# Adapter–expert product jobs and the first pair's attention: schedule of the last set-up matmuls, their PSUM banks and the wait that closes them

A Trainium2 kernel in raw Bass, reviewed for correctness before it was run.

## The reference

~~~python
import numpy as np
import jax
import jax.numpy as jnp
def _softmax(x, axis=-1):
    return jax.nn.softmax(x, axis=axis)
def _gelu(x):
    return jax.nn.gelu(x, approximate=True)
def _silu(x):
    return jax.nn.silu(x)
def _sigmoid(x):
    return jax.nn.sigmoid(x)
def _layernorm(x, axis=-1, eps=1e-05):
    m = jnp.mean(x, axis=axis, keepdims=True)
    v = jnp.var(x, axis=axis, keepdims=True)
    return (x - m) / jnp.sqrt(v + eps)
def _scatter_add(tgt, idx, src, axis=0):
    return tgt.at[idx].add(src)
def _segment_sum(src, seg, n):
    return jax.ops.segment_sum(src, seg, n)
kernel_name = 'mk_adaln_attn_ffn_d1_seqx_r8_74b6df'
def setup_inputs(seed: int=0):
    np.random.seed(seed)
    _w = jnp.asarray
    def _rec_inputs():
        import jax
        import jax.numpy as jnp
        _rk = jax.random.key(seed)
        x = -0.000125 + 0.9999 * jax.random.normal(jax.random.fold_in(_rk, 1), (8, 128, 512), jnp.float32)
        _lenS = 128 - jax.random.randint(jax.random.fold_in(_rk, 7), (8,), 0, max(1, 128 // 4) + 1, jnp.int32)
        _lenS2 = 128 - jax.random.randint(jax.random.fold_in(_rk, 8), (8,), 0, max(1, 128 // 4) + 1, jnp.int32)
        itok_B_14_62 = jax.random.randint(jax.random.fold_in(_rk, 11), (8,), 14, 63, jnp.int32)
        itok_B_3_7 = jax.random.randint(jax.random.fold_in(_rk, 12), (8,), 3, 8, jnp.int32)
        return (x, itok_B_14_62, itok_B_3_7)
    x, itok_B_14_62, itok_B_3_7 = _rec_inputs()
    def _L0_cond_setup():
        import jax, jax.numpy as jnp
        import numpy as np
        B, S, D_IN, D_OUT = (4, 256, 512, 512)
        L, R = (64, 16)
        LORA_ALPHA = 32
        LORA_SCALING = LORA_ALPHA / R
        key = jax.random.key(seed)
        k = jax.random.split(key, 6)
        return {'X': jax.random.normal(k[0], (B, S, D_IN), dtype=jnp.float32), 'W': jax.random.normal(k[1], (D_OUT, D_IN), dtype=jnp.float32) * (1.0 / np.sqrt(D_IN)), 'b': jax.random.normal(k[2], (D_OUT,), dtype=jnp.float32), 'lora_A': jax.random.normal(k[3], (L, D_IN, R), dtype=jnp.float32) * (1.0 / np.sqrt(D_IN)), 'lora_B': jax.random.normal(k[4], (L, D_OUT, R), dtype=jnp.float32) * (1.0 / np.sqrt(D_OUT)), 'lora_ids': jax.random.randint(k[5], (B,), 0, L, dtype=jnp.int64)}
    _L0_cond_all = _L0_cond_setup()
    _L0_cond_in = {k: v for k, v in _L0_cond_all.items() if k in ('W', 'b', 'lora_A', 'lora_B')}
    del _L0_cond_all
    def _L0_attn_setup():
        import jax, jax.numpy as jnp
        import numpy as np
        B, T, D = (1, 256, 512)
        H, G = (32, 8)
        HD = D // H
        REP = H // G
        KV_DIM = 2 * HD * G
        key = jax.random.key(seed)
        k0, k1, k2, k3 = jax.random.split(key, 4)
        x = jax.random.normal(k0, (B, T, D), dtype=jnp.float32)
        Wq = jax.random.normal(k1, (D, D), dtype=jnp.float32) * 0.02
        Wkv = jax.random.normal(k2, (D, KV_DIM), dtype=jnp.float32) * 0.02
        Wo = jax.random.normal(k3, (D, D), dtype=jnp.float32) * 0.02
        bo = jnp.zeros((D,), dtype=jnp.float32)
        return {'x': x, 'Wq': Wq, 'Wkv': Wkv, 'Wo': Wo, 'bo': bo}
    _L0_attn_all = _L0_attn_setup()
    _L0_attn_in = {k: v for k, v in _L0_attn_all.items() if k in ('Wq', 'Wkv', 'Wo', 'bo')}
    del _L0_attn_all
    def _L0_cond2_setup():
        import jax, jax.numpy as jnp
        import numpy as np
        RANK = 16
        ALPHA = 16.0
        SCALING = ALPHA / RANK
        N_ADAPTERS = 8
        IN_F = 512
        OUT_F = 512
        BATCH = 4
        SEQ = 256
        key = jax.random.key(seed)
        kx, ka, kb, ki = jax.random.split(key, 4)
        x = jax.random.normal(kx, (BATCH, SEQ, IN_F), dtype=jnp.float32)
        A = jax.random.normal(ka, (N_ADAPTERS, OUT_F, RANK), dtype=jnp.float32) * 0.02
        B = jax.random.normal(kb, (N_ADAPTERS, RANK, IN_F), dtype=jnp.float32) * 0.02
        adapter_ids = jax.random.randint(ki, (BATCH,), 0, N_ADAPTERS, dtype=jnp.int32)
        return {'x': x, 'A': A, 'B': B, 'adapter_ids': adapter_ids}
    _L0_cond2_all = _L0_cond2_setup()
    _L0_cond2_in = {k: v for k, v in _L0_cond2_all.items() if k in ('A', 'B')}
    del _L0_cond2_all
    def _L0_ffn_setup():
        import jax, jax.numpy as jnp
        import numpy as np
        BATCH, SEQ, D = (2, 256, 512)
        K, TOPK, RANK = (64, 16, 16)
        ALPHA = 32.0
        SCALING = ALPHA / RANK
        key = jax.random.key(seed)
        k1, k2, k3, k4 = jax.random.split(key, 4)
        x = jax.random.normal(k1, (BATCH, SEQ, D), dtype=jnp.float32)
        A = jax.random.normal(k2, (K, RANK, D), dtype=jnp.float32) * 0.02
        B = jax.random.normal(k3, (K, D, RANK), dtype=jnp.float32) * 0.02
        Wr = jax.random.normal(k4, (K, D), dtype=jnp.float32) * 0.02
        return {'x': x, 'A': A, 'B': B, 'Wr': Wr}
    _L0_ffn_all = _L0_ffn_setup()
    _L0_ffn_in = {k: v for k, v in _L0_ffn_all.items() if k in ('A', 'B', 'Wr')}
    del _L0_ffn_all
    return {'x': x, 'itok_B_14_62': itok_B_14_62, 'itok_B_3_7': itok_B_3_7, 'L0_cond_W': _L0_cond_in['W'], 'L0_cond_b': _L0_cond_in['b'], 'L0_cond_lora_A': _L0_cond_in['lora_A'], 'L0_cond_lora_B': _L0_cond_in['lora_B'], 'L0_attn_Wq': _L0_attn_in['Wq'], 'L0_attn_Wkv': _L0_attn_in['Wkv'], 'L0_attn_Wo': _L0_attn_in['Wo'], 'L0_attn_bo': _L0_attn_in['bo'], 'L0_cond2_A': _L0_cond2_in['A'], 'L0_cond2_B': _L0_cond2_in['B'], 'L0_ffn_A': _L0_ffn_in['A'], 'L0_ffn_B': _L0_ffn_in['B'], 'L0_ffn_Wr': _L0_ffn_in['Wr']}
def reference(x, itok_B_14_62, itok_B_3_7, L0_cond_W, L0_cond_b, L0_cond_lora_A, L0_cond_lora_B, L0_attn_Wq, L0_attn_Wkv, L0_attn_Wo, L0_attn_bo, L0_cond2_A, L0_cond2_B, L0_ffn_A, L0_ffn_B, L0_ffn_Wr):
    import jax
    import jax.numpy as jnp
    def _L0_cond_ref(X, W, b, lora_A, lora_B, lora_ids):
        import jax, jax.numpy as jnp
        import numpy as np
        B, S, D_IN, D_OUT = (4, 256, 512, 512)
        L, R = (64, 16)
        LORA_ALPHA = 32
        LORA_SCALING = LORA_ALPHA / R
        output = jnp.einsum('bsd,od->bso', X, W) + b
        A = lora_A[lora_ids]
        Bm = lora_B[lora_ids]
        inter = jnp.einsum('bwr,bsw->bsr', A, X)
        lora_out = output + jnp.einsum('bsr,bwr->bsw', inter, Bm) * LORA_SCALING
        return lora_out
    def _L0_attn_ref(x, Wq, Wkv, Wo, bo):
        import jax, jax.numpy as jnp
        import numpy as np
        B, T, D = (1, 256, 512)
        H, G = (32, 8)
        HD = D // H
        REP = H // G
        KV_DIM = 2 * HD * G
        b, t, d = x.shape
        q = jnp.dot(x, Wq).reshape(b, t, H, HD).transpose(0, 2, 1, 3)
        kv = jnp.dot(x, Wkv).reshape(b, t, G, 2, HD).transpose(2, 3, 0, 1, 4)
        k, v = (kv[:, 0], kv[:, 1])
        k = jnp.broadcast_to(k[:, :, None], (G, b, REP, t, HD)).reshape(b, H, t, HD)
        v = jnp.broadcast_to(v[:, :, None], (G, b, REP, t, HD)).reshape(b, H, t, HD)
        scores = jnp.einsum('bhqd,bhkd->bhqk', q, k)
        causal = jnp.triu(jnp.ones((t, t), dtype=bool), 1)
        scores = jnp.where(causal[None, None], -jnp.inf, scores)
        weights = jax.nn.softmax(scores * (1.0 / HD ** 0.5), axis=-1)
        ctx = jnp.einsum('bhqk,bhkd->bhqd', weights, v)
        ctx = ctx.transpose(0, 2, 1, 3).reshape(b, t, d)
        return jnp.dot(ctx, Wo) + bo
    def _L0_cond2_ref(x, A, B, adapter_ids):
        import jax, jax.numpy as jnp
        import numpy as np
        RANK = 16
        ALPHA = 16.0
        SCALING = ALPHA / RANK
        N_ADAPTERS = 8
        IN_F = 512
        OUT_F = 512
        BATCH = 4
        SEQ = 256
        B_sel = B[adapter_ids]
        A_sel = A[adapter_ids]
        Bx = jnp.einsum('bni,bri->bnr', x, B_sel)
        out = jnp.einsum('bnr,bor->bno', Bx, A_sel)
        return out * SCALING
    def _L0_ffn_ref(x, A, B, Wr):
        import jax, jax.numpy as jnp
        import numpy as np
        BATCH, SEQ, D = (2, 256, 512)
        K, TOPK, RANK = (64, 16, 16)
        ALPHA = 32.0
        SCALING = ALPHA / RANK
        prefix = x.shape[:-1]
        xf = x.reshape(-1, x.shape[-1])
        N = xf.shape[0]
        scores = xf @ Wr.T
        top_vals, top_idx = jax.lax.top_k(scores, TOPK)
        gates = jax.nn.softmax(top_vals, axis=-1)
        G = jnp.zeros((N, K), xf.dtype).at[jnp.arange(N)[:, None], top_idx].set(gates)
        h = jnp.einsum('nd,krd->nkr', xf, A)
        out = jnp.einsum('nkr,kdr->nd', h * G[:, :, None], B)
        return (out * SCALING).reshape(*prefix, -1)
    x = x + _L0_attn_ref(_L0_cond_ref(x, L0_cond_W, L0_cond_b, L0_cond_lora_A, L0_cond_lora_B, itok_B_14_62), L0_attn_Wq, L0_attn_Wkv, L0_attn_Wo, L0_attn_bo)
    x = x + _L0_ffn_ref(_L0_cond2_ref(x, L0_cond2_A, L0_cond2_B, itok_B_3_7), L0_ffn_A, L0_ffn_B, L0_ffn_Wr)
    return x
_drawn_inputs = setup_inputs
def setup_inputs(seed=0):
    import zlib
    import numpy as np
    out = dict(_drawn_inputs(seed))
    spreads = {'L0_attn_bo': (0.0, 0.1)}
    factors = {'L0_cond_lora_A': 3.103,
     'L0_cond_lora_B': 3.021,
     'L0_cond2_A': 8.0,
     'L0_cond2_B': 8.0,
     'L0_ffn_A': 8.0,
     'L0_ffn_B': 8.0,
     'L0_ffn_Wr': 8.0}
    for name, (base, spread) in spreads.items():
        noise = np.random.default_rng([zlib.crc32(name.encode()), seed]).standard_normal(out[name].shape)
        drawn = base * np.exp(spread * noise) if base else spread * noise
        out[name] = jnp.asarray(drawn.astype(out[name].dtype))
    for name, factor in factors.items():
        out[name] = (out[name] * factor).astype(out[name].dtype)
    return out
~~~

## The kernel before

This version passed the check below.

Parts that the change does not touch are left out, as marked.

~~~python
from contextlib import ExitStack
import concourse.bass as bass
from concourse import mybir
F32 = mybir.dt.float32
F32R = mybir.dt.float32r
BF16 = mybir.dt.bfloat16
I32 = mybir.dt.int32
ALU = mybir.AluOpType
ACT = mybir.ActivationFunctionType
AX_X = mybir.AxisListType.X
P = 128
def adaln_attn_ffn_kernel(nc, x, cond_ids, cond2_ids, W, b, lora_A, lora_B, Wq, Wkv, Wo, bo,
                          cond2_A, cond2_B, ffn_A, ffn_B, Wr, out):
    NBATCH, T, D = x.shape
    NPAIR = NBATCH // 2
    R = lora_A.shape[2]
    NLORA, NCOND2 = lora_A.shape[0], cond2_A.shape[0]
    KV = Wkv.shape[1]
    H, G, HD = 32, 8, 16
    REP = H // G
    C = D // P
    K, RF, _ = ffn_A.shape
    NI = K * RF // P
    NH = K * RF
    TOP8 = 2
    SCALE = float(HD) ** -0.5
    LORA_SCALE, FFN_SCALE = 2.0, 2.0
    FAR = -3.0e38
    assert T == P and NBATCH * R == P and G * HD == P and C == REP == 4 and 2 * K == P
    with ExitStack() as ctx:
        def sb(name, shape, dt=F32):
            return ctx.enter_context(nc.sbuf_tensor(name, shape, dt))
        def sem(name):
            return ctx.enter_context(nc.semaphore(name))
# ... lines 35 to 60 left out
        QKN = G // 2 * REP * P
        QX_flat, KX_flat = wf_flat[:, 0:2 * QKN], wf_flat[:, 2 * QKN:2 * QKN + 2 * G * P]
        QX = [QX_flat[:, s * QKN:(s + 1) * QKN].rearrange("p (j n) -> p j n", j=G // 2) for s in range(2)]
        KX = [KX_flat[:, s * G * P:(s + 1) * G * P].rearrange("p (j t) -> p j t", j=G) for s in range(2)]
        ranks_flat = sb("ranks_flat", [P, 3 * 2 * C * P], F32R)
        QUARTER = NBATCH // 2 * R
# ... lines 67 to 78 left out
        faT = big[:, 0:C * (NH + K)].rearrange("p (c n) -> p c n", c=C)
        woT = big[:, C * (NH + K):C * (NH + K) + C * D].rearrange("p (c r n) -> p c r n", c=C, r=REP)
        PT = [big[:, s * G * 4 * P:(s + 1) * G * 4 * P].rearrange("p (g n) -> p g n", g=G) for s in range(2)]
        fa_flat = sb("fa_flat", [P, NI * D])
        fa_sb = fa_flat[:, :].rearrange("p (i n) -> p i n", i=NI)
        hG = [fa_flat[:, n * NH:(n + 1) * NH] for n in range(2)]
        c32, z32 = [[fa_flat[:, at + s * n:at + (s + 1) * n] for s in range(2)]
                    for at, n in ((2 * NH, REP * P), (2 * NH + 2 * REP * P, P))]
        ROUTER = 2 * NH + 2 * (REP + 1) * P
        rs, rest, ex, gate = [[fa_flat[:, at + s * K:at + (s + 1) * K] for s in range(2)]
                              for at in range(ROUTER, ROUTER + 8 * K, 2 * K)]
        gate2 = [sb(f"gate2_{s}", [P, 2 * K]) for s in range(2)]
        wo_sb = sb("wo_sb", [P, REP, D])
        b_sb = sb("b_sb", [P, C])
        bo_sb = sb("bo_sb", [P, C])
        ids = sb("ids", [1, 2, NBATCH], I32)
        ca_sb = sb("ca_sb", [P, C, NBATCH * R])
        cb_sb = sb("cb_sb", [P, D])
        brow = sb("brow", [P, D + KV])
        bq = sb("bq", [P, REP])
        bkv_bc = brow[:, D:D + KV]
        bo_bc = brow[:, 0:D]
        cbT = sb("cbT", [P, C, P])
        bz = sb("bz", [P, 1])
        xs = [sb(f"xs{s}", [P, D]) for s in range(2)]
        xr_flat = sb("xr_flat", [P, 2 * D])
        xr = [xr_flat[:, s * D:(s + 1) * D] for s in range(2)]
        la_sb, lb_sb = [t.rearrange("p (c n) -> p c n", c=C) for t in xr]
        wr_sb = cb_sb[0:K, :]
        kn = xr_flat[:, :].rearrange("p (g j d) -> p g j d", g=G, j=G)
        vn = sb("vn", [P, G, G, HD])
        zx = sb("zx", [P, NBATCH, P])
        vpad = [sb(f"vpad{s}", [P, G, 32]) for s in range(2)]
        q_dram = nc.dram_tensor("q_dram", [2, NBATCH, P, REP * P], F32, kind="Internal").ap()
        k_dram = nc.dram_tensor("k_dram", [2, G, P, P], F32, kind="Internal").ap()
        mx = [sb(f"mx{s}", [P, REP, G]) for s in range(2)]
        mhl = [sb(f"mhl{s}", [P, REP, G, 2], BF16) for s in range(2)]
        rden, ctxT, zT, fin = cb_sb, xT[0], uT, xs
        gateT = cb_sb[:, 0:2 * P]
        top = [sb(f"top{s}", [P, 8 * TOP8]) for s in range(2)]
        nmax = [sb(f"nmax{s}", [P, 1]) for s in range(2)]
        gsum = [sb(f"gsum{s}", [P, 2]) for s in range(2)]
        X = [ctx.enter_context(nc.psum_tensor(f"X{s}", [P, 1024], F32)) for s in range(2)]
        CX = [ctx.enter_context(nc.psum_tensor(f"CX{s}", [P, 512], F32)) for s in range(2)]
        DN = [ctx.enter_context(nc.psum_tensor(f"DN{s}", [P, 512], F32)) for s in range(2)]
        PV = [CX[0][:, :], X[0][:, 0:512]]
        bank = [X[0][:, 0:512], X[0][:, 512:1024], X[1][:, 0:512], X[1][:, 512:1024],
                CX[0][:, :], CX[1][:, :], DN[0][:, :], DN[1][:, :]]
        NB = len(bank)
        consts = sem("consts")
        pool_step = sem("pool_step")
        zeroed = sem("zeroed")
        maxsel_ready, kx_zeroed = sem("maxsel_ready"), sem("kx_zeroed")
        dve_passed, pool_passed = sem("dve_passed"), sem("pool_passed")
        ids_in = sem("ids_in")
        w_in = [sem(f"w_in{c}") for c in range(C)]
        w_high, w_low = sem("w_high"), sem("w_low")
        ranks_high, ranks_low = sem("ranks_high"), sem("ranks_low")
        bias_in, bo_in = sem("bias_in"), sem("bo_in")
        la_in, lb_in, lb_pool_in = sem("la_in"), sem("lb_in"), sem("lb_pool_in")
        ca_in, cb_in = sem("ca_in"), sem("cb_in")
        wo_in = sem("wo_in")
        fa_in = sem("fa_in")
        fb_in = sem("fb_in")
        wr_in = sem("wr_in")
        fb_step = sem("fb_step")
        fb_ready = sem("fb_ready")
        pre_high = sem("pre_high")
        pre_ps = sem("pre_ps")
        pre_out = [sem("pre_dve"), sem("pre_act")]
        x_in = sems("x_in")
        xr_in = sems("xr_in")
        xT_ps, xT_high, xT_ready = sem("xT_ps"), sem("xT_high"), sem("xT_ready")
        u_ps, u_high, u_ready = sem("u_ps"), sem("u_high"), sem("u_ready")
        kv_ps, kv_ready, zx_ready = sem("kv_ps"), sem("kv_ready"), sem("zx_ready")
        kT_ps, khigh_ready, klow_ready, k_stored = sem("kT_ps"), sem("khigh_ready"), sem("klow_ready"), sem("k_stored")
        q_ps, qhigh_ready, qlow_ready, q_stored = sem("q_ps"), sem("qhigh_ready"), sem("qlow_ready"), sem("q_stored")
        qk_in, vpad_ready = sem("qk_in"), sems("vpad_ready")
        s_ps, max_ready, mhi_ready, m_ready = sems("s_ps"), sems("max_ready"), sems("mhi_ready"), sems("m_ready")
        mT_ps, mT_ready = sems("mT_ps"), sems("mT_ready")
        st_ps, exp_ready, pm_ready = sems("st_ps"), sems("exp_ready"), sems("pm_ready")
        den_ps, pv_ps, rden_ready, c_ready, c_high, ctx_ready = (
            sems("den_ps"), sems("pv_ps"), sems("rden_ready"), sems("c_ready"), sems("c_high"), sems("ctx_ready"))
        z_ps, z_sum, z_high, z_ready = sems("z_ps"), sems("z_sum"), sems("z_high"), sems("z_ready")
        r_ps, h_ps = sems("r_ps"), sems("h_ps")
        topk, gexp = sems("topk"), sems("gexp")
        dstep, CHAIN = sems("dstep"), 9
        gT_ps, gT_ready, hG_ready, hGT_high, hGT_ready = sem("gT_ps"), sem("gT_ready"), sems("hG_ready"), sems("hGT_high"), sems("hGT_ready")
        o_ps, xb_ready, fin_ready, stored = sems("o_ps"), sems("xb_ready"), sems("fin_ready"), sems("stored")
        jobs = [("fold", n, part) for n in range(C + 1) for part in ("q", "kv")]
        jobs += [("bias_row", 0, "q"), ("bias_row", 0, "kv"), ("cbT", 0, ""), ("bias_col", 0, ""), ("bz", 0, "")]
        NFIRST = len(jobs)
        jobs += [("woT", r, "") for r in range(REP)] + [("faT", i, "") for i in range(NI)] + [("wrT", 0, "")]
        NLAST = len(jobs)
        jobs += [("wob", 0, "")] + [("mm", n, "") for n in range(3)]
        NSCORES = len(jobs) - 1
        at = {job: j for j, job in enumerate(jobs)}
        SPLIT = ("fold", "cbT", "wob", "mm")
        by_act = [job[0] not in SPLIT and j % 2 == 1 for j, job in enumerate(jobs)]
        def finished(n):
            return n - sum(by_act[:n]), sum(by_act[:n])
        def wait_jobs(eng, n):
            eng.wait_ge(pre_out[0], finished(n)[0])
            if finished(n)[1]:
                eng.wait_ge(pre_out[1], finished(n)[1])
        def bank_number(j):
            if j < 2 * (C + 1):
                return j % NB
            if j < NFIRST:
                return (j + 2) % NB
            if j < NLAST:
                return (2, 3, 4, 5, 6, 7, 3, 5, 7, 2, 4, 0, 1)[j - NFIRST]
            return 4 + (j - NLAST) % 2
        def job_bank(j):
            return bank[bank_number(j)]
        def wait_bank(eng, j):
            k = max(k for k in range(j) if bank_number(k) == bank_number(j))
            eng.wait_ge(pre_out[by_act[k]], finished(k + 1)[by_act[k]])
        def job_io(job):
            kind, n, part = job
            o = job_bank(at[job])
            if kind == "fold" and part == "q":
                return (o.rearrange("p (g r d) -> p r g d", g=G, r=REP),
                        [wf[:, a, n, 0:D].rearrange("p (r g d) -> p r g d", r=REP, g=G) for a in range(2)])
            if kind == "fold":
                return (o[:, 0:KV].rearrange("p (g t d) -> p t g d", g=G, t=2),
                        [wf[:, a, n, D:D + KV].rearrange("p (t g d) -> p t g d", t=2, g=G) for a in range(2)])
            if kind == "bias_row" and part == "q":
                return (o.rearrange("p (g r d) -> p r g d", g=G, r=REP),
                        brow[:, 0:D].rearrange("p (r g d) -> p r g d", r=REP, g=G))
            if kind == "bias_row":
                return (o[:, 0:KV].rearrange("p (g t d) -> p t g d", g=G, t=2),
                        bkv_bc.rearrange("p (t g d) -> p t g d", t=2, g=G))
            if kind == "bias_col":
                return o[:, 0:REP], bq[:, :]
            if kind == "cbT":
                return (o.rearrange("p (c q n) -> p c q n", c=C, q=2),
                        [adapters[:, a].rearrange("p c (q n) -> p c q n", q=4)[:, :, 0::3, :] for a in range(2)])
            if kind == "woT":
                return o.rearrange("p (c n) -> p c n", c=C), woT[:, :, n, :]
            if kind == "faT":
                return o.rearrange("p (c n) -> p c n", c=C), faT[:, :, n * P:(n + 1) * P]
            if kind == "wrT":
                return o[:, 0:C * K].rearrange("p (c n) -> p c n", c=C), faT[:, :, NH:NH + K]
            if kind == "wob":
                return o.rearrange("p (r n) -> p r n", r=REP), [wob_parts[:, a] for a in range(2)]
            if kind == "bz":
                return o[:, 0:1], bz[:, :]
            lo, hi = 512 * n, min(512 * n + 512, NH + K)
            return o[:, 0:hi - lo], [mm_parts[:, a, lo:hi] for a in range(2)]
        def place(n):
            return (n + NBATCH // 2) % NBATCH
        def load_wqkv(eng, c):
            eng.dma_start(wq_sb[:, c, :], Wq.rearrange("(p c) n -> p c n", c=C)[:, c]).then_inc(w_in[c], 16)
            eng.dma_start(wkv_sb[:, c, :], Wkv.rearrange("(p c) n -> p c n", c=C)[:, c]).then_inc(w_in[c], 16)
        def load_lora_B(eng, first, end, done):
            with eng.Fori(first, end) as n:
                a = eng.value_load(ids[0:1, 0, bass.ds(n, 1)], min_val=0, max_val=NLORA - 1)
                eng.dma_start(lb_sb[:, :, bass.ds(R * n, R)], lora_B[bass.ds(a, 1)].rearrange(
                    "a (p c) r -> p (a c) r", c=C)).then_inc(done, 16)
        block = ctx.enter_context(nc.Block())
        @block.sync
        def _(sp):
            for c in range(2):
                sp.dma_start(w_sb[:, c, :], W.rearrange("(p c) n -> p c n", c=C)[:, c]).then_inc(w_in[c], 16)
                if c:
                    load_wqkv(sp, c)
            sp.dma_start(ids[:, 0, :], cond_ids.rearrange("(a n) -> a n", a=1)).then_inc(ids_in, 16)
            sp.dma_start(ids[:, 1, :], cond2_ids.rearrange("(a n) -> a n", a=1)).then_inc(ids_in, 16)
            for c in range(2, C):
                sp.dma_start(w_sb[:, c, :], W.rearrange("(p c) n -> p c n", c=C)[:, c]).then_inc(w_in[c], 16)
                load_wqkv(sp, c)
            sp.dma_start(b_sb[:, :], b.rearrange("(p c) -> p c", c=C)).then_inc(bias_in, 16)
            sp.dma_start(bo_sb[:, :], bo.rearrange("(p c) -> p c", c=C)).then_inc(bias_in, 16)
            for s in range(2):
                sp.dma_start(xs[s][:, :], x[s]).then_inc(x_in[s], 16)
            sp.wait_ge(ids_in, 32)
            load_lora_B(sp, 0, NBATCH // 2, lb_in)
            for first in (0, NBATCH // 2):
                with sp.Fori(0, NBATCH // 2) as n:
                    a = sp.value_load(ids[0:1, 0, bass.ds(n + first, 1)], min_val=0, max_val=NLORA - 1)
                    sp.dma_start(la_sb[:, :, bass.ds(R * n + R * place(first), R)], lora_A[bass.ds(a, 1)].rearrange(
                        "a (p c) r -> p (a c) r", c=C)).then_inc(la_in, 16)
            def load_x(i):
                sp.wait_ge(xT_ps, 2 * i)
                for s in range(2):
                    sp.dma_start(xs[s][:, :], x[bass.ds(2 * i + s, 1)].rearrange("a t n -> (a t) n")).then_inc(x_in[s], 16)
            fbv = ffn_B.rearrange("k n r -> k (n r)")
            sp.wait_ge(w_low, C)
            sp.dma_start(fb_raw[0:K, :], fbv).then_inc(fb_in, 16)
            sp.dma_start(fb_raw[K:2 * K, 0:D * RF - 1], fbv[:, 1:D * RF]).then_inc(fb_in, 16)
# ... lines 270 to 335 left out
        def _(pool):
# ... lines 337 to 356 left out
            for n in (0, NBATCH // 2):
                then_wait(pool.tensor_copy(ownz[:, n:n + NBATCH // 2], own[:, place(n):place(n) + NBATCH // 2]))
            then_wait(pool.tensor_scalar(own2[:, :], own[:, :], LORA_SCALE, None, ALU.mult))
            then_wait(pool.memset(causal[:, :, :], 0.0))
            then_wait(pool.affine_select(out=causal[:, :, :], in_=causal[:, :, :], compare_op=ALU.is_ge,
# ... lines 362 to 439 left out
        def _(act):
# ... lines 441 to 451 left out
            def act_jobs(first, end):
                for j in range(first, end):
                    src, dst = job_io(jobs[j])
                    if jobs[j][0] in SPLIT:
                        act.wait_ge(pre_ps, j + 1)
                        act.activation(dst[0], src, ACT.Copy).then_inc(pre_high, 1)
# ... lines 458 to 491 left out
            act.wait_ge(fb_ready, 1)
            act_jobs(NFIRST, len(jobs))
            def numerators(i):
                for s in range(2):
# ... lines 496 to 518 left out
        def _(dve):
# ... lines 520 to 531 left out
            def dve_jobs(first, end):
                for j in range(first, end):
                    src, dst = job_io(jobs[j])
                    if jobs[j][0] in SPLIT:
                        dve.wait_ge(pre_high, sum(job[0] in SPLIT for job in jobs[:j + 1]))
                        if jobs[j][0] == "cbT":
                            dve.tensor_copy(cbT[:, :, :].rearrange("p c (q n) -> p c q n", q=2), src)
                        dve.tensor_tensor(dst[1], src, dst[0].bitcast(F32), ALU.subtract).then_inc(pre_out[0], 1)
# ... lines 540 to 552 left out
            def over_x(t, h, more=True):
                dve.wait_ge(u_ps, t + 1)
                for s in range(2):
                    last = dve.tensor_scalar(uT[:, 0, s, :], DN[0][:, s * P:(s + 1) * P],
                                             own2[:, bass.ds(2 * t + s, 1)], None, ALU.mult)
                last.then_inc(u_high, 1)
                dve.wait_ge(u_high, t + 1)
# ... lines 560 to 599 left out
            dve.tensor_tensor(k_parts[1], X[0][:, :].rearrange("p (g t) -> p g t", g=G), k_parts[0].bitcast(F32),
                              ALU.subtract).then_inc(klow_ready, 1)
            dve_jobs(NFIRST + 6, NSCORES)
            def maxima(i, with_jobs=False):
                for u in range(REP):
# ... lines 605 to 608 left out
                for s in range(2):
                    dve.wait_ge(max_ready[s], 4 * i + 4)
                    dve.tensor_scalar(mhl[s][:, :, :, 0], mx[s][:, :, :], -1.0, None, ALU.mult)\
                       .then_inc(mhi_ready[s], 1)
                for s in range(2):
# ... lines 614 to 626 left out
                if with_jobs:
                    dve_jobs(NSCORES, len(jobs))
            def finish(i, s):
                dve.wait_ge(o_ps[s], i + 1)
                dve.wait_ge(xb_ready[s], i + 1)
                dve.tensor_tensor(fin[s][:, :], CX[s][:, :], xr[s], ALU.add).then_inc(fin_ready[s], 1)
            def context_and_gates(i, before=None):
                if before is not None:
                    finish(before, 0)
                for s in range(2):
                    dve.wait_ge(den_ps[s], i + 1)
# ... lines 638 to 674 left out
                for s in range(2):
                    dve.wait_ge(dstep[s], CHAIN * i + 2)
                    dve.tensor_scalar(nmax[s][:, :], top[s][:, 0:1], -1.0, None, ALU.mult).then_inc(topk[s], 1)
                step(3, lambda s: dve.match_replace(rest[s], top[s][:, 0:8], rs[s], FAR))
                step(4, lambda s: dve.max(top[s][:, 8:16], rest[s]))
# ... lines 680 to 686 left out
                step(9, lambda s: dve.tensor_scalar(gate2[s].rearrange("p (a k) -> p a k", a=2),
                                                    gate[s].unsqueeze(1).broadcast_to([P, 2, K]), gsum[s][:, 1:2],
                                                    FFN_SCALE, ALU.mult, ALU.mult))
                if before is not None:
                    finish(before, 1)
                dve.wait_ge(gT_ps, i + 1)
                dve.tensor_copy(gateT, DN[0][:, 0:2 * P]).then_inc(gT_ready, 1)
# ... lines 694 to 702 left out
            with dve.Fori(0, NPAIR - 1) as i:
                maxima(i + 1)
                context_and_gates(i + 1, before=i)
            for s in range(2):
                finish(NPAIR - 1, s)
        @block.tensor
        def _(pe):
# ... lines 710 to 747 left out
            def over_x():
# ... lines 749 to 754 left out
                for j in range(NFIRST, NFIRST + 2):
                    run_job(j)
                pe.wait_ge(kv_ready, NPAIR)
                for g in range(G):
                    last = pe.transpose(X[0][:, g * P:(g + 1) * P], kn[:, g, :, :].rearrange("p j d -> p (j d)"), ident[:, :])
                last.then_inc(kT_ps, 1)
                pe.wait_ge(zx_ready, NPAIR)
            def run_job(j):
                kind, n, part = jobs[j]
                o = job_bank(j)
                if NFIRST <= j < NLAST and bank_number(j) < 2:
                    pe.wait_ge(klow_ready, 1)
                else:
                    wait_bank(pe, j)
                if kind in ("fold", "bias_row"):
                    pe.wait_ge(ranks_low, 1)
                    rhs = wq_parts if part == "q" else wkv_parts
                    for c in range(C):
                        lhsT = both(lambda a: lb_parts[:, a, c] if kind == "fold"
                                    else b_parts[:, a, c:c + 1].broadcast_to([P, P]))
                        last = three(o[:, 0:rhs.shape[3]], lhsT, both(lambda a: rhs[:, a, c]),
                                     start=(c == 0), stop=(c == C - 1))
                elif kind == "bias_col":
                    wait_jobs(pe, at[("bias_row", 0, "q")] + 1)
                    for r in range(REP):
                        last = pe.matmul(o[:, r:r + 1], brow[0:1, r * P:(r + 1) * P], ident[0:1, 0:1],
                                         start=True, stop=True)
                elif kind in ("cbT", "woT", "faT", "wrT"):
                    if kind == "cbT":
                        pe.wait_ge(cb_in, 16 * NBATCH)
                    if kind == "woT" and n == 0:
                        pe.wait_ge(wo_in, 16 * G)
                    if kind == "faT" and n == 0:
                        pe.wait_ge(fa_in, 32)
                    if kind == "wrT":
                        pe.wait_ge(wr_in, 16)
                    rows = {"cbT": cb_sb[:, :], "woT": wo_sb[:, n % REP, :], "faT": fa_sb[:, n, :], "wrT": wr_sb}[kind]
                    m = rows.shape[0]
                    for c in range(C):
                        last = pe.transpose(o[:, c * m:(c + 1) * m], rows[:, c::C], ident[0:m, 0:m])
                elif kind == "wob":
                    wait_jobs(pe, at[("woT", REP - 1, "")] + 1)
                    for r in range(REP):
                        for c in range(C):
                            last = pe.matmul(o[:, r * P:(r + 1) * P], woT[:, c, r, :], cbT[:, c, :],
                                             start=(c == 0), stop=(c == C - 1))
                elif kind == "bz":
                    wait_jobs(pe, at[("cbT", 0, "")] + 1)
                    for c in range(C):
                        last = pe.matmul(o[:, 0:1], cbT[:, c, :], bo_sb[:, c:c + 1], start=(c == 0), stop=(c == C - 1))
                else:
                    wait_jobs(pe, at[("wrT", 0, "")] + 1)
                    pe.wait_ge(ca_in, 16 * NBATCH)
                    lo, hi = 512 * n, min(512 * n + 512, NH + K)
                    for c in range(C):
                        last = pe.matmul(o[:, 0:hi - lo], ca_sb[:, c, :], faT[:, c, lo:hi],
                                         start=(c == 0), stop=(c == C - 1))
                last.then_inc(pre_ps, 1)
            for c in range(C):
                for signal, products in ((w_high, ((0, 0),)), (w_low, ((0, 1), (1, 0)))):
                    pe.wait_ge(signal, c + 1)
                    for j in range(2 * C):
                        _, n, part = jobs[j]
                        rhs = wq_parts if part == "q" else wkv_parts
                        for a, b in products:
                            last = pe.matmul(job_bank(j)[:, 0:rhs.shape[3]], w_parts[:, a, c, n::C], rhs[:, b, c],
                                             start=(c == a == b == 0), stop=(c == C - 1 and a == 1))
                        if c == C - 1 and signal is w_low:
                            last.then_inc(pre_ps, 1)
            for j in range(2 * C, NFIRST):
                if jobs[j][0] == "cbT":
                    pe.wait_ge(consts, 1)
                if j == NFIRST - 2:
                    wait_jobs(pe, 4)
                    turn_x(0)
                run_job(j)
            over_x()
            for j in range(NFIRST + 2, NSCORES):
                run_job(j)
            wait_jobs(pe, NLAST)
            pe.wait_ge(maxsel_ready, 2)
            EXPERTS = [(n, 0, b) for n in range(NI) for b in range(2)] + [(n, 1, 0) for n in range(NI)]
            def experts_out(i, s, first, end):
                for m in range(first, end):
                    n, a, b = EXPERTS[m]
                    if n % (NI // 2) == 0 and s == 0 and b == 0:
                        half = n // (NI // 2)
                        pe.wait_ge((hGT_high, hGT_ready)[a][half], i + 1)
                    last = pe.matmul(CX[s][:, :], hGT[:, a, n, s, :], fb_parts[b][:, n, :],
                                     start=False, stop=(m == len(EXPERTS) - 1))
                    if m == len(EXPERTS) - 1:
                        last.then_inc(o_ps[s], 1)
            def scores(i, before=None):
                for u in range(REP):
                    for s in range(2):
                        if u == 0:
                            pe.wait_ge(qk_in, 9 * 16 * (i + 1))
                            if before is not None:
                                pe.wait_ge(hG_ready[s], before + 1)
                        else:
                            pe.wait_ge(max_ready[s], 4 * i + u)
                        for half in range(2):
                            pe.matmul(X[s][:, half * 512:(half + 1) * 512], identb[:, :], causal[:, :, :],
                                      start=True, stop=False)
                            for j in (2 * half, 2 * half + 1):
                                last = pe.matmul(X[s][:, j * 2 * P:(j + 1) * 2 * P], QX[s][0:96, j, u * P:(u + 1) * P],
                                                 KX[s][0:96, 2 * j:2 * j + 2, :], start=False, stop=(j % 2 == 1))
                        last.then_inc(s_ps[s], 1)
                        if before is not None:
                            experts_out(before, 0, 2 * (2 * u + s), 2 * (2 * u + s) + 2)
                    if before is None and u == 1:
                        run_job(NSCORES)
                if before is not None:
                    experts_out(before, 0, 16, 20)
                for s in range(2):
                    pe.wait_ge(m_ready[s], i + 1)
                    for r in range(REP):
                        last = pe.matmul(DN[s][96:96 + 2 * G, r * P:(r + 1) * P], mhl[s][:, r, :, :], identb[:, :],
                                         start=True, stop=True)
                    last.then_inc(mT_ps[s], 1)
                    if before is not None:
                        experts_out(before, 0, 20 + 2 * s, 22 + 2 * s)
            def attention_and_hidden(i, before=None):
                def second_scores(s, u):
                    pe.wait_ge(mT_ready[s], 4 * i + u + 1)
                    if u >= 2:
                        pe.wait_ge(exp_ready[s], 4 * i + u - 1)
                    elif s == 1:
                        pe.wait_ge(exp_ready[0], 4 * i + u + 3)
                    for j in range(2):
                        last = pe.matmul(X[u % 2][:, j * 512:(j + 1) * 512], KX[s][0:112, 2 * u + j, :],
                                         QX[s][0:112, u, :], start=True, stop=True)
                    last.then_inc(st_ps[s], 1)
                def fill(first, end):
                    if before is not None:
                        experts_out(before, 1, first, end)
                def denominators(s, e):
                    pe.wait_ge(pm_ready[s], 4 * i + 4)
                    for l in range(4):
                        last = pe.matmul(DN[s][32 * l:32 * l + 32, :], onespad[:, e, :], PT[s][:, 2 * l + e, :],
                                         start=(e == 0), stop=(e == 1))
                    if e == 1:
                        last.then_inc(den_ps[s], 1)
                def contexts(s):
                    pe.wait_ge(vpad_ready[s], i + 1)
                    if before is not None and s == 0:
                        pe.wait_ge(fin_ready[0], before + 1)
                    for e in range(2):
                        for l in range(4):
                            last = pe.matmul(PV[s][32 * l:32 * l + 32, :], vpad[s][:, 2 * l + e, :], PT[s][:, 2 * l + e, :],
                                             start=(e == 0), stop=(e == 1))
                    last.then_inc(pv_ps[s], 1)
                def z_from_context(s, low):
                    for r in range(REP):
                        for b in range(1 if low else 2):
                            last = pe.matmul(DN[s][:, 0:P], wob_parts[:, b, r], ctxT[:, low, r, s, :],
                                             start=(low == r == b == 0), stop=(low == 1 and r == REP - 1))
                    if low:
                        last.then_inc(z_ps[s], 1)
                def attention_out(s, low):
                    for r in range(REP):
                        for b in range(1 if low else 2):
                            pe.matmul(CX[s][:, :], ctxT[:, low, r, s, :], wo_parts[b][:, r, :],
                                      start=(low == r == b == 0), stop=False)
                def router_scores(s):
                    pe.wait_ge(z_ready[s], i + 1)
                    three(DN[s][:, 256:256 + K], both(lambda a: zT[:, a, s, :]),
                          both(lambda a: mm_parts[:, a, NH:NH + K]), start=True, stop=True).then_inc(r_ps[s], 1)
                second_scores(0, 0)
                second_scores(0, 1)
                fill(0, 4)
                second_scores(0, 2)
                fill(4, 6)
                second_scores(0, 3)
                fill(6, 7)
                second_scores(1, 0)
                fill(7, 10)
                second_scores(1, 1)
                fill(10, 11)
                second_scores(1, 2)
                denominators(0, 0)
                second_scores(1, 3)
                denominators(0, 1)
                contexts(0)
                for e in range(2):
                    denominators(1, e)
                contexts(1)
                if before is None:
                    wait_jobs(pe, len(jobs))
                    pe.wait_ge(fb_ready, 2)
                pe.wait_ge(c_high[0], i + 1)
                z_from_context(0, 0)
                attention_out(0, 0)
                pe.wait_ge(ctx_ready[0], i + 1)
                z_from_context(0, 1)
                attention_out(0, 1)
                pe.wait_ge(c_high[1], i + 1)
                z_from_context(1, 0)
                pe.wait_ge(ctx_ready[1], i + 1)
                z_from_context(1, 1)
                router_scores(0)
                fill(11, 16)
                router_scores(1)
                fill(16, 24)
                for n in range(NI):
                    half, at_n = divmod(n, NI // 2)
                    last = three(X[half][:, at_n * 2 * P:(at_n + 1) * 2 * P], both(lambda a: mm_parts[:, a, n * P:(n + 1) * P]),
                                 both(lambda a: zT[:, a]), start=True, stop=True)
                    if at_n == NI // 2 - 1:
                        last.then_inc(h_ps[half], 1)
                for s in range(2):
                    pe.wait_ge(dstep[s], CHAIN * (i + 1))
                    last = pe.transpose(DN[0][:, s * P:(s + 1) * P], gate2[s][:, :], ident[:, :])
                last.then_inc(gT_ps, 1)
                if before is not None:
                    pe.wait_ge(fin_ready[1], before + 1)
                attention_out(1, 0)
                attention_out(1, 1)
            scores(0)
            attention_and_hidden(0)
            with pe.Fori(0, NPAIR - 1) as i:
                scores(i + 1, before=i)
                attention_and_hidden(i + 1, before=i)
            for s in range(2):
                experts_out(NPAIR - 1, s, 0, len(EXPERTS))
_INS = ['x', 'itok_B_14_62', 'itok_B_3_7', 'L0_cond_W', 'L0_cond_b', 'L0_cond_lora_A', 'L0_cond_lora_B',
        'L0_attn_Wq', 'L0_attn_Wkv', 'L0_attn_Wo', 'L0_attn_bo', 'L0_cond2_A', 'L0_cond2_B',
        'L0_ffn_A', 'L0_ffn_B', 'L0_ffn_Wr']
_OUTS = [((8, 128, 512), 'float32')]
def kernel(**inputs):
    import numpy as _np
    import concourse.bacc as _bacc
    from concourse import mybir as _mybir
    from concourse.bass_utils import run_bass_kernel_spmd as _run
    nc = _bacc.Bacc("TRN2", target_bir_lowering=False, num_devices=1)
    arrays, args = {}, []
    for name in _INS:
        a = _np.ascontiguousarray(inputs[name])
        arrays[f"in_{name}_dram"] = a
        args.append(nc.dram_tensor(f"in_{name}_dram", a.shape, _mybir.dt.from_np(a.dtype), kind="ExternalInput").ap())
    for i, (shape, dtype) in enumerate(_OUTS):
        dt = _mybir.dt.from_np(_np.dtype(dtype))
        args.append(nc.dram_tensor(f"out_{i}_dram", shape, dt, kind="ExternalOutput").ap())
    adaln_attn_ffn_kernel(nc, *args)
    r = _run(nc, [arrays], core_ids=[0])
    return r.results[0]["out_0_dram"]
~~~

## The change

The set-up ends with three matmul jobs, ("mm", 0..2), which multiply the conditioning adapters into the expert and router weights. The change moves one more of them out of the serial prologue and into the first pair's score rounds, where TensorE otherwise waits for VectorE's maxima. NSCORES drops by one, so jobs 30 and 31 are issued after score rounds 0 and 1, and VectorE finishes both at the end of the first maxima. Because the newly deferred job sits in the bank that the first context product writes, the wait for all jobs moves ahead of `contexts(0)`.

~~~diff
--- before.py
+++ after.py
@@ -170,9 +170,9 @@
         NFIRST = len(jobs)
         jobs += [("woT", r, "") for r in range(REP)] + [("faT", i, "") for i in range(NI)] + [("wrT", 0, "")]
         NLAST = len(jobs)
         jobs += [("wob", 0, "")] + [("mm", n, "") for n in range(3)]
-        NSCORES = len(jobs) - 1
+        NSCORES = len(jobs) - 2
         at = {job: j for j, job in enumerate(jobs)}
         SPLIT = ("fold", "cbT", "wob", "mm")
         by_act = [job[0] not in SPLIT and j % 2 == 1 for j, job in enumerate(jobs)]
         def finished(n):
@@ -861,10 +861,10 @@
                                                  KX[s][0:96, 2 * j:2 * j + 2, :], start=False, stop=(j % 2 == 1))
                         last.then_inc(s_ps[s], 1)
                         if before is not None:
                             experts_out(before, 0, 2 * (2 * u + s), 2 * (2 * u + s) + 2)
-                    if before is None and u == 1:
-                        run_job(NSCORES)
+                    if before is None and u < 2:
+                        run_job(NSCORES + u)
                 if before is not None:
                     experts_out(before, 0, 16, 20)
                 for s in range(2):
                     pe.wait_ge(m_ready[s], i + 1)
@@ -934,14 +934,15 @@
                 second_scores(1, 2)
                 denominators(0, 0)
                 second_scores(1, 3)
                 denominators(0, 1)
+                if before is None:
+                    wait_jobs(pe, len(jobs))
                 contexts(0)
                 for e in range(2):
                     denominators(1, e)
                 contexts(1)
                 if before is None:
-                    wait_jobs(pe, len(jobs))
                     pe.wait_ge(fb_ready, 2)
                 pe.wait_ge(c_high[0], i + 1)
                 z_from_context(0, 0)
                 attention_out(0, 0)
~~~

## The check

The check is the build for the chip, then a run in the instruction-level simulator with its race detector on. The run must end, and the outputs must be finite and agree with the reference within bounds. The ways it can end:

A. it passes
B. a data race: two accesses to the same memory (SBUF, PSUM or DRAM) that nothing orders, a PSUM bank conflict among them
C. a semaphore race: a wait that different increments can meet, or an increment or clear that is not ordered with a wait and can change what the wait sees
D. deadlock or hang: instructions wait on each other for ever, whether the build finds the cycle, the simulator stops, or the run times out
E. NaN or inf turns up in an output or on the way
F. wrong values: finite, but they differ from the reference by more than the check allows
G. a read of memory that was never written or still holds another tile's data, or an access out of bounds
H. the build refuses the kernel: no space, an operand or instruction that the hardware rules do not allow, or a check of the builder such as low-precision accumulation
I. the chip stops the program with an error

## The review, before the run

**Job numbers.** With C=4, REP=4 and NI=8, the fold jobs are 0–9, the bias, cbT and bz jobs are 10–14, and NFIRST=15. woT is 15–18, faT 19–26, wrT 27, and NLAST=28. wob is 28 and mm0–mm2 are 29–31. NSCORES goes from 31 to 30. PE runs `range(NFIRST + 2, NSCORES)`, which is 17–29, then `run_job(NSCORES + u)` gives 30 at u=0 and 31 at u=1. DVE runs up to 29, then `dve_jobs(NSCORES, len(jobs))` gives 30 and 31. ACT still runs `act_jobs(NFIRST, len(jobs))`. Each job is issued once per engine in the same order, so `pre_ps >= j + 1` and the `pre_high` counts (14 for job 30, 15 for job 31) keep their meaning.

**Bank of the moved job (highest risk).** `4 + (j - NLAST) % 2` puts wob in 4, mm0 in 5, mm1 in 4 and mm2 in 5. Bank 4 is CX[0], and `PV = [CX[0][:, :], X[0][:, 0:512]]` makes `contexts(0)` write it. DVE now reads job 30 from CX[0] only at the end of `maxima(0)`. With the wait in its old place after `contexts(1)`, nothing visible would order that read before the PE write. The diff places `wait_jobs(pe, len(jobs))` directly before `contexts(0)`. It waits for every DVE increment of `pre_out[0]`, including those of jobs 30 and 31. ACT's copy of the same bank comes before DVE's subtract through `pre_high`, so both readers are covered.

**Bank 4 before job 30.** `wait_bank(pe, 30)` finds k=28 and waits until DVE has finished wob. DVE does that in `dve_jobs(NFIRST + 6, NSCORES)`, before `maxima`. Job 31 waits on job 29, which is also in that range. Bank 5 (CX[1]) is next written by PE long after the all-jobs wait.

**PSUM conflicts meanwhile.** In `scores(0)` and `second_scores`, PE writes X and DN. `experts_out` is skipped because `before is None`. The late reads of CX[0] and CX[1] therefore meet no PE write. The start=True that opens job 30 clears written bits only in its own bank, as the Trainium skill's PSUM page describes, so the scores in X are unaffected.

**Deadlock.** `run_job(30)` needs jobs 27 and 28 and `ca_in`, none of which waits on the scores. DVE reaches jobs 30 and 31 after the maxima, which need `s_ps` and at most products of later PE work. At the moved wait, PE has already issued all score rounds, the mT transposes, all eight `second_scores` and the denominators of s=0. DVE waits for `den_ps` only in `context_and_gates`, after the jobs. ACT waits for `pre_ps` 32 before its numerators, and PE supplies it at u=1 without needing ACT's numerators. No cycle is visible.

**Operands that share memory.** Job 30 reads faT in `big`, which PT overlays. PT's exponentials come after ACT's wait for `pre_ps` 32 and after `st_ps`, and both follow jobs 30 and 31 in PE order. `ca_sb` has its own tensor. QX and KX overlay `wf_flat`, which mm jobs do not read. Results go to `mm_parts[:, a, 512:1024]`, first read by the hidden matmuls n=4..7 after the all-jobs wait. The router's part comes from mm2 and is read after it too.

**Loop trips.** The changed branches need `before is None`. The body of `pe.Fori(0, NPAIR - 1)` is the same as before, and no semaphore total changes.

**Numerics and build.** The products, shapes, dtypes and the high/low split are unchanged. Only their order in time moves.

**Least trust.** The omitted middle of `maxima` and the omitted definition of `mm_parts` deserve the least trust. An omitted wait that assumed job 30 finished before the scores, or a DVE wait in `maxima` on `contexts(0)`, would break this. The earlier version already deferred job 31 along the same path into the same tensor, which makes either unlikely.

A 92%, B 3%, C 0.5%, D 2%, E 0.5%, F 1%, G 0.5%, H 0.4%, I 0.1%.

Forecast: A

## The result

The version passed the check.

## An earlier try

An earlier version of this change failed with a data race:

~~~text
PsumBankConflict: PSUM bank conflict (core 0): PE WRITE(CX0) and the earlier DVE READ(CX0) both use PSUM bank 4, partitions 0-31, and nothing orders them: the earlier instruction is DVE instruction #125 and engine PE is only synchronized with DVE instructions through #124. Two engines may not access one 2048-byte PSUM bank within the same 32-partition quadrant at the same time, reads included and whether or not their bytes overlap (here partitions 0-127 on DVE and 0-31 on PE): the bank is one single-ported RAM per partition and the hardware does not arbitrate. On trn2 the NEFF runs to completion and NRT reports TRAINIUM_NC_ERROR_TYPE_PSUM_COLLISION (NRT_EXEC_COMPLETED_WITH_ERR, code 1004), a colliding read can return corrupted data and a colliding Activation or DVE write is mostly dropped; measured for every pairing of a PE write, an Activation read or write and a DVE read or write in one block, clean across quadrants and across banks. Order the two with a semaphore wait, or put them on different banks. (neuron-cc's scheduler fences such pairs, in a pass concourse does not run; Tile serializes the accesses to each PSUM bank.)
[cut]
~~~

From that version to this one:

~~~diff
--- before.py
+++ after.py
@@ -929,24 +929,25 @@
                 fill(6, 7)
                 second_scores(1, 0)
                 fill(7, 10)
                 second_scores(1, 1)
                 fill(10, 11)
                 second_scores(1, 2)
                 denominators(0, 0)
                 second_scores(1, 3)
                 denominators(0, 1)
+                if before is None:
+                    wait_jobs(pe, len(jobs))
                 contexts(0)
                 for e in range(2):
                     denominators(1, e)
                 contexts(1)
                 if before is None:
-                    wait_jobs(pe, len(jobs))
                     pe.wait_ge(fb_ready, 2)
                 pe.wait_ge(c_high[0], i + 1)
                 z_from_context(0, 0)
                 attention_out(0, 0)
                 pe.wait_ge(ctx_ready[0], i + 1)
                 z_from_context(0, 1)
                 attention_out(0, 1)
                 pe.wait_ge(c_high[1], i + 1)
                 z_from_context(1, 0)
~~~

## Which parts matter

Each of these was run through the same check:

- the change without its part at lines 174 to 174 (from `NSCORES = len(jobs) - 1`) of the kernel before: was refused by the build ("IndexError: list index out of range /   line 708, in adaln_attn_ffn_kernel: @block.tensor /   line 974, in _: scores(0)")
- the change without its part at lines 938 to 938 (from `contexts(0)`) of the kernel before: failed with a data race ("PsumBankConflict: PSUM bank conflict (core 0): PE WRITE(CX0) and the earlier DVE READ(CX0) both use PSUM bank 4, partitions 0-31, and nothing orders them: the earlier instruction is DVE instruction #125 and engine PE is only synchronized with DVE instructions through #124. Two engines may not access one 2048-byte PSUM bank within the same 32-partition quadrant at the same time, reads included and whether or not their bytes overlap (here partitions 0-127 on DVE and 0-31 on PE): the bank is one single-ported RAM per partition and the hardware does not arbi")
- the change without its part at lines 943 to 943 (from `wait_jobs(pe, len(jobs))`) of the kernel before: passed the check

## Why

**Bank 4, the decisive place.** The bank formula `4 + (j - NLAST) % 2` gives, with NLAST=28, bank 5 to job 29 (mm0), bank 4 to job 30 (mm1) and bank 5 to job 31 (mm2). Bank 4 is `CX[0][:, :]`, and `PV = [CX[0][:, :], X[0][:, 0:512]]` makes `contexts(0)` the next PE writer of it in the first pair.

In the version before, DVE finished job 30 in `dve_jobs(NFIRST + 6, NSCORES)`, ahead of the maxima. After the change NSCORES is 30, so DVE finishes job 30 in `dve_jobs(NSCORES, len(jobs))` at the end of the first maxima.

Counting `by_act`, nine of the 32 jobs end on ACT: 11, 13, 15, 17, 19, 21, 23, 25 and 27. DVE's subtract for job 30 is therefore increment 22 of `pre_out[0]`, and job 31's is 23. PE's highest earlier wait on that semaphore is `wait_bank` for job 31. It looks back to job 29 and asks for 21, which is one short of job 30. The moved `wait_jobs(pe, len(jobs))` asks for 23 and 9.

**What the runs decide.** The earlier try left the wait after `contexts(1)` and raced. The run without the new wait before `contexts(0)` gave the same message: "PE WRITE(CX0) and the earlier DVE READ(CX0) both use PSUM bank 4". PE partitions 0-31 fit the l=0 matmul of `contexts(0)`, which writes `PV[s][32 * l:32 * l + 32, :]`. That the DVE read is job 30's subtract is an inference from the code. The tool's #124 and #125 number DVE instructions, not increments of `pre_out[0]`: PE also waits on `max_ready` and `m_ready`, whose increments are in omitted lines, and it is the tool's message that shows no such wait covers the read.

With both waits kept, the kernel passed. The early wait is therefore what matters, and deleting the later one only removes a repeat. The later place sufficed before because only job 31 was deferred. Its bank 5, `CX[1]`, is not written again by PE in the first pair, after job 31 itself, until after that place.

**Job numbering.** `run_job(NSCORES + u)` for u=0 and 1 needs NSCORES=30. With the old 31 the second call asks for job 32 of a list that ends at 31, and the build stopped with "IndexError: list index out of range". The opposite slip is NSCORES=30 with the old `u == 1` call. PE would then never issue job 31, and ACT would wait for `pre_ps` 32 without end. That variant was not run.

**Progress.** PE reaches the moved wait after the score rounds, the `mT_ps` signals, all eight `second_scores` and the denominators of s=0. DVE's increments 22 and 23 come at the end of `maxima`. DVE's wait on `den_ps` comes later in its code, in `context_and_gates`. The run ended, so nothing in the omitted lines closes a cycle.

**Shared operands.** Job 30 reads `faT`, which lies in `big` under PT. PE issues jobs 30 and 31 in order. ACT goes through `act_jobs(NFIRST, len(jobs))`, whose last entry waits for `pre_ps` 32, before the numerators defined after it.

**What is not settled.** No timing is shown, so whether the move shortens the run is open. The omitted part of `maxima` is covered only by the passing run.

## On a chip

No chip run is shown, and neither is any gain in time. The PSUM page of the Trainium skill says that colliding accesses to one bank and quadrant end a run on trn2 with status 1004 and can corrupt the data read; the code now orders this pair by the wait before `contexts(0)`. Nothing shown settles the output's accuracy on a chip.

## The review in hindsight

The forecast of A was right. The deciding step was computing the bank of the moved job, finding that `PV` makes `contexts(0)` its next writer, and noting that DVE's read of job 30 now comes at the end of `maxima(0)`. The review said that "With the wait in its old place after `contexts(1)`, nothing visible would order that read before the PE write." The earlier try shows exactly that race.

The progress argument also held: it listed what PE has already issued at the moved wait and saw that DVE asks for `den_ps` only after the jobs.

The review did not work out the values of `pre_out[0]`: 21 from `wait_bank` for job 31, 22 for job 30, 23 at the moved wait. Those numbers would have made the claim exact for that semaphore, but the conclusion did not depend on them. No real flaw was found.

## What to carry to other kernels

When a job is deferred, look up its buffer or PSUM bank and find the next writer of it, and for a PSUM bank also the next access by any other engine, reads included; a wait that was early enough for one deferred job can be too late for another job in another bank. Compute the semaphore value the writer has already waited for and compare it with the increment of the last deferred reader: here 21 against 22. Check also whether a wait on any other semaphore orders the pair. If a wait is moved earlier, check in code order that the engine which raises it needs nothing the waiting engine issues after that point. Where an index base and the calls that use it change together, count the indices through the end of the list.
